# A change to a kernel

A Trainium2 kernel in Tile for eight cores. Each change is traced through the code before it is run; then its result is given, and at the end why.

## The inputs

From the reference program:

~~~python
kernel_name = 'mk_recurrent_d2_jaxref_r8_94a98e'
~~~

The reference program's inputs, by name, type and shape, before any split over the cores:

~~~text
L0_attn_x: bfloat16 [8, 512, 128]
L0_attn_Wq: bfloat16 [128, 128]
L0_attn_Wk: bfloat16 [128, 128]
L0_attn_Wv: bfloat16 [128, 128]
L0_attn_Wo: bfloat16 [128, 128]
L0_ffn_gate_w: bfloat16 [8, 128]
L0_ffn_expert_w: bfloat16 [8, 128, 128]
L1_attn_Wq: bfloat16 [128, 128]
L1_attn_bq: bfloat16 [128]
L1_attn_Wk: bfloat16 [128, 128]
L1_attn_bk: bfloat16 [128]
L1_attn_Wv: bfloat16 [128, 128]
L1_attn_bv: bfloat16 [128]
L1_attn_Wo: bfloat16 [128, 128]
L1_attn_bo: bfloat16 [128]
L1_attn_slopes: bfloat16 [16]
L1_ffn_Wg: bfloat16 [128, 8]
L1_ffn_W1: bfloat16 [8, 128, 256]
L1_ffn_W2: bfloat16 [8, 256, 128]
~~~

## The kernel

This version passes the check below. Lines that stand in the diff are not repeated here, as marked.

~~~python
import numpy as np
import concourse.bass as bass
from concourse import mybir
from concourse.kernels.custom_comms.mesh import tile_mesh_allgather_device
F = mybir.ActivationFunctionType
A = mybir.AluOpType
X = mybir.AxisListType.X
f32 = mybir.dt.float32
f16 = mybir.dt.float16
bf16 = mybir.dt.bfloat16
T = 4
SC = float(1.0 / np.sqrt(8.0))
NEG = -60000.0
def input_shard_spec():
    return {"L0_attn_x": (("core_a", "core_b", "hbm"), None, None)}
def _consts():
    QH = np.zeros((128, 4, 128), np.float32)
    QL, KH, KL = QH.copy(), QH.copy(), QH.copy()
    for g in range(4):
        for i in range(4):
            for r in range(8):
                s = 8 * (4 * g + i) + r
                QH[s, g, 32 * i + r] = 1
                QH[s, g, 32 * i + 8 + r] = 1
                QL[s, g, 32 * i + 16 + r] = 1
                KH[s, g, 32 * i + r] = 1
                KL[s, g, 32 * i + 8 + r] = 1
                KH[s, g, 32 * i + 16 + r] = 1
    ident = np.eye(128, dtype=np.float32)
    i32 = np.tile(np.eye(32, dtype=np.float32), (4, 1))
    MK = np.zeros((32, 4, 128), np.float32)
    MT = np.zeros((32, 4, 128), np.float32)
    n = np.arange(128)
    for c in range(4):
        for p in range(32):
            MT[p, c] = np.where(n > 32 * c + p, NEG, 0)
            MK[p, c] = np.where(32 * c + p > n, NEG, 0)
    perm = np.zeros((128, 128), np.float32)
    perm[n ^ 1, n] = 1
    a16 = np.concatenate([ident, perm], 1).astype(np.float16)
    b16 = np.concatenate([m.reshape(128, 512) for m in (KH, KL, QH, QL)], 1).astype(np.float16)
    c16 = np.concatenate([i32, np.tile(MK.reshape(32, 512), (4, 1)), np.tile(MT.reshape(32, 512), (4, 1))], 1).astype(np.float16)
    inv = 10000.0 ** (-np.arange(4) * 2.0 / 8)
    ang = np.arange(512)[None, :] * np.tile(np.repeat(inv, 2), 16)[:, None]
    sgn = np.tile(np.array([-1.0, 1.0]), 64)[:, None]
    sel2 = np.zeros((128, 36), np.float32)
    for i in range(4):
        for r in range(8):
            sel2[32 * i + r, 8 * i + r] = 1
            sel2[32 * i + 8 + r, 8 * i + r] = 1
        sel2[32 * i + 16, 32 + i] = 1
    pref = np.tile(np.arange(8, 0, -1, dtype=np.float32), (128, 4))
    p32 = np.arange(128) % 32
    onesc = np.stack([p32 == 26, p32 == 27, p32 == 24, p32 == 25], 1).astype(np.float32)
    pos = (((p32 == 24) | (p32 == 25))[:, None] * np.arange(512)[None, :]).astype(np.float32)
    a32 = np.concatenate([ident, onesc], 1).astype(np.float32)
    b32 = np.concatenate([np.cos(ang), sgn * np.sin(ang)], 1).astype(np.float32)
    c32 = np.concatenate([sel2, pref, pos], 1).astype(np.float32)
    return a16, b16, c16, a32, b32, c32
def kernel(tc, ins, outs):
    nc = tc.nc
    pe, dve, act, pool, sp = nc.tensor, nc.vector, nc.scalar, nc.gpsimd, nc.sync
    cs = _consts()
    dc = [nc.inline_tensor(m, name=f"own_const{k}") for k, m in enumerate(cs)]
    from collections import deque
    from contextlib import ExitStack
    with ExitStack() as es:
        cp = es.enter_context(tc.sbuf_pool(name="const", bufs=1))
        wk = es.enter_context(tc.sbuf_pool(name="work", bufs=3))
        pp = es.enter_context(tc.sbuf_pool(name="probs", bufs=12))
        psS = es.enter_context(tc.psum_pool(name="psS", bufs=3))
        psT = es.enter_context(tc.psum_pool(name="psT", bufs=3))
        psH = es.enter_context(tc.psum_pool(name="psH", bufs=1))
# ... lines 74 to 83 stand in the diff
                    sl = [(k, c + j) for j in range(n)]
                    if all(stamp[x] is not None for x in sl):
# ... lines 86 to 107 stand in the diff
        a16, b16, c16, a32, b32, c32 = ct
        wraw = [cp.tile([128, 4, 128], bf16, name=f"wraw{L}") for L in range(2)]
        sp.dma_start(out=x[:, 0, :], in_=xv[:, 0, :])
        act.dma_start(out=a16[:], in_=dc[0][:])
        sp.dma_start(out=wraw[0][:, 1, :], in_=ins["L0_attn_Wk"][:, :])
        act.dma_start(out=wraw[0][:, 0, :], in_=ins["L0_attn_Wq"][:, :])
        sp.dma_start(out=a32[:], in_=dc[3][:])
        act.dma_start(out=b32[:], in_=dc[4][:])
        sp.dma_start(out=wraw[0][:, 2, :], in_=ins["L0_attn_Wv"][:, :])
        sp.dma_start(out=b16[:], in_=dc[1][:])
        sp.dma_start(out=x[:, 1:4, :], in_=xv[:, 1:4, :])
        sp.dma_start(out=c16[:], in_=dc[2][:])
        sp.dma_start(out=wraw[0][:, 3, :], in_=ins["L0_attn_Wo"][:, :])
        ident32 = a32[:, 0:128]
        onesc = a32[:, 128:132]
        sel2 = c32[:, 0:36]
        sel2h = cp.tile([128, 36], f16, name="sel2h")
        pref = c32[:, 36:68].rearrange("p (t e) -> p t e", e=8)
        pos = c32[:, 68:580]
        cosT = b32[:, 0:512]
        sinT = b32[:, 512:1024]
        ident16 = a16[:, 0:128]
        perm16 = a16[:, 128:256]
        KH, KL, QH, QL = [b16[:, 512 * k:512 * k + 512].rearrange("p (g n) -> p g n", g=4) for k in range(4)]
        i32 = c16[:, 0:32]
        MT = c16[:, 544:1056].rearrange("p (c n) -> p c n", c=4)
        MK = c16[:, 32:544].rearrange("p (c n) -> p c n", c=4)
        sp.dma_start(out=c32[:], in_=dc[5][:])
        gw = cp.tile([8, 128], bf16, name="gw")
        sp.dma_start(out=gw[:], in_=ins["L0_ffn_gate_w"][:, :])
        ewraw = cp.tile([128, 8, 128], bf16, name="ewraw")
        sp.dma_start(out=ewraw[:], in_=ins["L0_ffn_expert_w"].rearrange("e f h -> f e h"))
        for k, n in enumerate(("Wq", "Wk", "Wv", "Wo")):
            sp.dma_start(out=wraw[1][:, k, :], in_=ins[f"L1_attn_{n}"][:, :])
        bx = cp.tile([128, 3, 4], bf16, name="bx")
        dve.memset(bx[:], 0.0)
        bor = cp.tile([128, 128], bf16, name="bor")
        dve.memset(bor[:], 0.0)
        sp.dma_start(out=bor[0:1, :], in_=ins["L1_attn_bo"][None, :])
        bvc = cp.tile([128, 1], bf16, name="bvc")
        sp.dma_start(out=bvc[:], in_=ins["L1_attn_bv"][:, None])
        for k, n in enumerate(("bq", "bk")):
            v = ins[f"L1_attn_{n}"].rearrange("(g b r) -> b r g", g=4, b=4)
            for b in range(4):
                sp.dma_start(out=bx[32 * b:32 * b + 8, k, :], in_=v[b])
        sv = ins["L1_attn_slopes"].rearrange("(g b) -> b g", g=4)
        for b in range(4):
            sp.dma_start(out=bx[32 * b + 24:32 * b + 26, 2, :], in_=sv[b].unsqueeze(0).to_broadcast([2, 4]))
        wg = cp.tile([128, 8], bf16, name="wg")
        sp.dma_start(out=wg[:], in_=ins["L1_ffn_Wg"][:, :])
        W1 = cp.tile([128, 8, 256], bf16, name="W1")
        sp.dma_start(out=W1[:], in_=ins["L1_ffn_W1"].rearrange("e d f -> d e f"))
        W2 = cp.tile([128, 8, 2, 128], bf16, name="W2")
        sp.dma_start(out=W2[:], in_=ins["L1_ffn_W2"].rearrange("e (c p) d -> p e c d", p=128))
        act.preload_act_table(F.Exp)
        mhalf = cp.tile([128, 1], f32, name="mhalf")
        dve.memset(mhalf[:], -0.5)
        st8 = {}
        for L in range(2):
            st8[L] = dict(
                hi=cp.tile([128, T, 128], f16, name=f"xnhi{L}"),
                lo=cp.tile([128, T, 128], f16, name=f"xnlo{L}"),
                Qa=cp.tile([128, 4, 512], f16, name=f"Qa{L}"),
                Ka=cp.tile([128, 4, 512], f16, name=f"Ka{L}"),
                VA=cp.tile([128, T, 16, 32], f16, name=f"VA{L}"),
                g2=cp.tile([128, T, 128], f32, name=f"g2{L}"),
                CB=cp.tile([128, 32, 128], f16, name=f"CB{L}"),
                XM=cp.tile([128, 8, T, 128], f16, name=f"XM{L}"),
                cd=dr.tile([32, 128], f16, name=f"cd{L}"),
            )
        s0, s1 = st8[0], st8[1]
        x1 = cp.tile([128, T, 128], f32, name="x1")
        x2 = cp.tile([128, T, 128], bf16, name="x2")
        HC = cp.tile([128, 16, 512], f16, name="HC")
        wT = [cp.tile([128, 5, 128], bf16, name=f"wT{L}") for L in range(2)]
# ... lines 183 to 215 stand in the diff
                slh = cp.tile([128, 4], f16, name="slh")
                pool.tensor_copy(slh[:], sl32[:])
                pool.tensor_tensor(out=sl32[:], in0=sl32[:], in1=slh[:], op=A.subtract)
                pool.tensor_scalar(out=sl32[:], in0=sl32[:], scalar1=onesc[:, 3:4], scalar2=None, op0=A.mult)
                sh = cp.tile([128, 4], f32, name="sh")
# ... lines 221 to 245 stand in the diff
            dve.bn_stats(out=st[:], in_=xin)
            mv = wk.tile([128, 2], f32, name="mv")
            dve.bn_aggr(out=mv[:], in_=st[:])
            ve = wk.tile([128, 1], f32, name="ve")
# ... lines 250 to 335 stand in the diff
        def st_ops(n):
            L, t, half = units[n // 8]
            gl, b = n % 8 // 4, n % 4
            Ka, Q2 = st8[L]["Ka"], Q2s[n // 8]
            g = half * 2 + gl
            nj = t + 1 if L == 0 else T
            rg = slice(32 * b, 32 * b + 32)
            ST = psT.tile([128, 512], f32, tag="T", name="ST")
            ops, masks = [], []
            for j in range(nj):
                ops.append((ST[:, j * 128:(j + 1) * 128], Ka[rg, g, j * 128:(j + 1) * 128], Q2[rg, gl, :], True, not (L == 0 and j == t), b))
            if L == 0:
                for c in range(4):
                    masks.append((ST[:, t * 128 + 32 * c:t * 128 + 32 * c + 32], MT[rg, c, :], i32[rg, :], False, c == 3, b))
            return ST, nj * 128, ops, masks
        def s_ops(i):
            L, t, half = units[i // 8]
            gl, b = i % 8 // 4, i % 4
            if i % 8 == 0:
                Ms[i // 8] = Mt[i // 8 % NM]
            W = (t + 1) * 128 if L == 0 else 512
            g = half * 2 + gl
            rg = slice(32 * b, 32 * b + 32)
            S = psS.tile([128, 512], f32, tag="S", name="S")
            ops = [(S[:, :W], st8[L]["Qa"][rg, g, t * 128:t * 128 + 128], st8[L]["Ka"][rg, g, 0:W], True, L == 1, b)]
            masks = []
            if L == 0:
# ... lines 363 to 368 stand in the diff
            for k in range(max(len(sts), len(ss))):
                a = sts[k] if k < len(sts) else (None, 0, [], [])
                b = ss[k] if k < len(ss) else (None, 0, [], [])
                seq = a[2][:1] + b[2] + a[2][1:]
                for c in range(4):
# ... lines 374 to 417 stand in the diff
            dve.tensor_tensor(
# ... lines 419 to 440 stand in the diff
                dve.tensor_tensor(out=s[:], in0=ps, in1=cbias[:], op=A.add)
                dve.tensor_tensor(out=s[:], in0=s[:], in1=g2, op=A.mult)
                dve.tensor_tensor(out=x2[:, t, :], in0=s[:], in1=x1[:, t, :], op=A.add)
# ... lines 444 to 451 stand in the diff
            dve.tensor_reduce(out=mx[:, :n], in_=gs, axis=X, op=A.max)
            eq = wk.tile([128, T, 8], f32, name="eq")
            dve.tensor_tensor(out=eq[:, :n], in0=gs, in1=bc(mx[:, :n]), op=A.is_equal)
            dve.tensor_tensor(out=eq[:, :n], in0=eq[:, :n], in1=pref[:, :n], op=A.mult)
            m2 = wk.tile([128, T], f32, name="m2")
            dve.tensor_reduce(out=m2[:, :n], in_=eq[:, :n], axis=X, op=A.max)
# ... lines 458 to 546 stand in the diff
            w2 = wk.tile([128, T], f32, name="w2")
            dve.tensor_tensor(out=w2[:, :n], in0=ee[:, :n], in1=w1[:, :n], op=A.mult)
            cc = wk.tile([128, T, 8], f32, name="cc")
# ... lines 550 to 710 stand in the diff
~~~

## The check

Each version is built for the chip and then run in the instruction-level simulator with its race detector on. The run must end, and the outputs must be finite and agree with the reference within bounds. A version can fail by a data race, a semaphore race, a deadlock, NaN or inf, wrong values, a read of memory that it has not written, or a refusal by the build. The simulator fills memory that was never written with NaN and refuses most reads of bytes that still belong to an earlier tile. Tile gives a tile its slot at its first write; tiles of one tag take their slots in the order in which the code first writes them, while other ready work may be reordered; a deadlock over slots is found when the kernel is built.

## Change 1, to the kernel above

~~~diff
--- before.py
+++ after.py
@@ -74,10 +74,20 @@
         dr = es.enter_context(tc.tile_pool(name="dr", bufs=1, space=bass.MemoryType.DRAM))
         def mm(out, lhsT, rhs, start, stop, **kw):
             return pe.matmul(out, lhsT, rhs, start=start, stop=stop, skip_group_check=True, **kw)
+        V = {"PE": 0.0, "ACT": 0.0, "DVE": 0.0, "Pool": 0.0}
+        HOP = 0.22
+        def use(e, cost, *deps):
+            V[e] = max([V[e]] + [d + HOP for d in deps]) + cost
+            return V[e]
+        def A_(n, *deps):
+            return use("ACT", 0.055 + 0.00083 * n, *deps)
+        def D_(n, *deps):
+            return use("DVE", 0.07 + 0.00104 * n, *deps)
+        def P_(k, *deps):
+            return use("PE", 0.107 * k, *deps)
         HB = [psH.tile([128, 4, 128], f32, name=f"HB{k}") for k in range(2)]
-        stamp = {(k, c): 8 * 0 + c for k in range(2) for c in range(4)}
-        clock = [100]
-        def grab(n=1):
+        stamp = {(k, c): 0.0 for k in range(2) for c in range(4)}
+        def peek(n):
             best = None
             for k in range(2):
                 for c in range(0, 4, n):
@@ -86,22 +96,17 @@
                         age = max(stamp[x] for x in sl)
                         if best is None or age < best[0]:
                             best = (age, sl)
-            if best is None:
-                return None
+            return best
+        def grab(n):
+            best = peek(n)
             for x in best[1]:
                 stamp[x] = None
             k, c = best[1][0]
+            V["PE"] = max(V["PE"], best[0] + HOP)
             return HB[k][:, c:c + n, :].rearrange("p c n -> p (c n)"), best[1]
-        def alloc(n=1):
-            while True:
-                r = grab(n)
-                if r is not None:
-                    return r
-                yield
-        def free(h):
-            clock[0] += 1
+        def free(h, t):
             for x in h:
-                stamp[x] = clock[0]
+                stamp[x] = t
         x = cp.tile([128, T, 128], bf16, name="x")
         xv = ins["L0_attn_x"][0].rearrange("(t p) d -> p t d", p=128)
         ct = [cp.tile(list(m.shape), f32 if k >= 3 else f16, name=f"cst{k}") for k, m in enumerate(cs)]
@@ -183,33 +188,35 @@
         woT = [cp.tile([128, 128], f32 if L == 0 else bf16, name=f"woT{L}") for L in range(2)]
         wx = cp.tile([128, 2, 16, 32], bf16, name="wx")
         QB = cp.tile([128, 4], f32, name="QB")
-        KC = cp.tile([128, 4, 512], f32, name="KC")
+        kb = cp.tile([128, 4], f32, name="kb")
         cbias = cp.tile([128, 128], f32, name="cbias")
         NM = 4
         Mt = [cp.tile([128, 4, 32], f16, name=f"Mt{k}") for k in range(NM)]
         for k in range(NM):
             dve.memset(Mt[k][:], 0.0)
         mi = [0]
-        def weights(L):
+        def weights(L, t0):
             for k, dst in ((1, 0), (0, 2)):
-                ps, h = yield from alloc(2)
+                ps, h = yield (2, t0)
                 mm(ps[:, 0:128], wraw[L][:, k, :], ident16, True, True)
                 if L == 0:
                     mm(ps[:, 128:256], wraw[L][:, k, :], perm16, True, True)
-                yield
+                p = P_(2 - L)
                 if L == 0:
                     act.copy(wT[0][:, dst:dst + 2, :], ps.rearrange("p (k n) -> p k n", k=2))
                 else:
                     act.copy(wx[:, dst // 2, :, 0:8], ps[:, 0:128].rearrange("p (h r) -> p h r", r=8))
-                free(h)
-            ps, h = yield from alloc(2)
+                r = A_(256 >> L, p)
+                free(h, r)
+            done[f"wqk{L}"] = r
+            ps, h = yield (2, t0)
             mm(ps[:, 0:128], wraw[L][:, 2, :], ident16, True, True)
             mm(ps[:, 128:256], wraw[L][:, 3, :], ident16, True, True)
-            yield
+            p = P_(2)
             act.copy(wT[L][:, 4, :], ps[:, 0:128])
             act.mul(woT[L][:], ps[:, 128:256], 0.5)
-            free(h)
-            yield
+            r = A_(300, p)
+            free(h, r)
             if L == 1:
                 sl32 = cp.tile([128, 4], f32, name="sl32")
                 pool.tensor_scalar(out=sl32[:], in0=bx[:, 2, :], scalar1=float(np.sqrt(8.0)), scalar2=None, op0=A.mult)
@@ -221,25 +228,20 @@
                 pool.tensor_scalar(out=sh[:], in0=slh[:], scalar1=onesc[:, 2:3], scalar2=None, op0=A.mult)
                 pool.tensor_tensor(out=QB[:], in0=sh[:], in1=sl32[:], op=A.add)
                 pool.tensor_tensor(out=QB[:], in0=QB[:], in1=bx[:, 0, :], op=A.add)
-                kb = cp.tile([128, 4], f32, name="kb")
                 pool.tensor_tensor(out=kb[:].rearrange("p (a c) -> p a c", c=2), in0=bx[:, 1, :].rearrange("p (a c) -> p a c", c=2), in1=onesc[:, 0:2].unsqueeze(1).to_broadcast([128, 2, 2]), op=A.add)
-                for g in range(4):
-                    for t in range(T):
-                        pool.tensor_scalar(out=KC[:, g, t * 128:(t + 1) * 128], in0=pos[:, t * 128:(t + 1) * 128], scalar1=kb[:, g:g + 1], scalar2=None, op0=A.add)
-                        if t % 2:
-                            yield
                 bvB = cp.tile([128, 128], bf16, name="bvB")
                 pool.tensor_copy(bvB[:], bvc[:].to_broadcast([128, 128]))
                 hal = cp.tile([128, 128], bf16, name="hal")
                 pool.memset(hal[:], 0.5)
-                yield
-                ps, h = yield from alloc()
+                q = use("Pool", 2.5)
+                ps, h = yield (1, max(q, r))
                 mm(ps, bvB[:], woT[1][:], True, False)
                 mm(ps, hal[:], bor[:], False, True)
-                yield
                 dve.tensor_copy(cbias[:], ps)
-                free(h)
-        def ln_T(L, t):
+                r = D_(128, P_(2))
+                free(h, r)
+            return r
+        def ln_T(L, t, t0):
             xin = (x if L == 0 else x1)[:, t, :]
             s = st8[L]
             st = wk.tile([128, 6], f32, name="st")
@@ -250,86 +252,100 @@
             dve.tensor_scalar(out=ve[:], in0=mv[:, 1:2], scalar1=1e-5, scalar2=None, op0=A.add)
             rs = wk.tile([128, 1], f32, name="rs")
             pool.tensor_tensor(out=rs[:], in0=ve[:], in1=mhalf[:], op=A.pow)
-            yield
+            r = use("DVE", 0.45, t0 - HOP)
+            r = use("Pool", 0.5, r)
             xn = wk.tile([128, 128], f32, name="xn")
             dve.tensor_scalar(out=xn[:], in0=xin, scalar1=mv[:, 0:1], scalar2=rs[:], op0=A.subtract, op1=A.mult)
-            yield
-            ps, h = yield from alloc()
+            r = max(V["DVE"], r + HOP) + 0.25
+            V["DVE"] += 0.25
+            ps, h = yield (1, r)
             pe.transpose(ps, xn[:], ident32)
-            yield
             act.copy(s["hi"][:, t, :], ps)
+            r = A_(128, P_(2))
+            done[f"hi{L}{t}"] = r
             dve.tensor_tensor(out=s["lo"][:, t, :], in0=ps, in1=s["hi"][:, t, :], op=A.subtract)
-            free(h)
-            yield
+            r = D_(128, r)
+            free(h, r)
+            return r
         def v_part(L, t):
             s = st8[L]
-            ps, h = yield from alloc()
+            ps, h = yield (1, done[f"n{L}{t}"])
             mm(ps, s["hi"][:, t, :], wT[L][:, 4, :], True, L == 1)
             if L == 0:
                 mm(ps, s["lo"][:, t, :], wT[L][:, 4, :], False, True)
-            yield
+            p = P_(2 - L)
             vp = ps.rearrange("p (h r) -> p h r", r=8)
             act.copy(s["VA"][:, t, :, 0:8], vp)
+            r = A_(128, p)
             if L == 0:
                 dve.tensor_tensor(out=s["VA"][:, t, :, 8:16], in0=vp, in1=s["VA"][:, t, :, 0:8], op=A.subtract)
-            free(h)
+                r = D_(128, r)
+            free(h, r)
+            return r
         def qk0(t, k, fast):
             s = s0
             sl = slice(t * 128, t * 128 + 128)
             w = 2 if k == 0 else 0
-            ps, h = yield from alloc(2)
+            ps, h = yield (2, max(done[f"n0{t}"], done["wqk0"]))
             for c in range(2):
                 o = ps[:, c * 128:(c + 1) * 128]
                 mm(o, wT[0][:, w + c, :], s["hi"][:, t, :], True, False)
                 mm(o, wT[0][:, w + c, :], s["lo"][:, t, :], False, True)
-            yield
-            eng = dve if fast else pool
+            p = P_(4)
+            eng, en, ec = (dve, "DVE", 0.2) if fast else (pool, "Pool", 0.4)
             hi = wk.tile([128, 128], f16, name="qkhi")
             lo = wk.tile([128, 128], f16, name="qklo")
             ta = wk.tile([128, 128], f32, name="ta")
             tb = wk.tile([128, 128], f32, name="tb")
             dve.tensor_tensor(out=ta[:], in0=ps[:, 0:128], in1=cosT[:, sl], op=A.mult)
             dve.tensor_tensor(out=tb[:], in0=ps[:, 128:256], in1=sinT[:, sl], op=A.mult)
-            free(h)
+            r = D_(260, p)
+            free(h, r)
             eng.tensor_tensor(out=ta[:], in0=ta[:], in1=tb[:], op=A.add)
-            yield
+            r = use(en, ec, r)
             act.copy(hi[:], ta[:])
+            r = A_(170, r)
             eng.tensor_tensor(out=lo[:], in0=ta[:], in1=hi[:], op=A.subtract)
-            yield
+            r = use(en, ec, r)
             H, Lo = (QH, QL) if k == 0 else (KH, KL)
             for half in range(2):
-                ps, h = yield from alloc(2)
+                ps, h = yield (2, r)
                 for i in range(2):
                     g = half * 2 + i
                     o = ps[:, i * 128:(i + 1) * 128]
                     mm(o, H[:, g, :], hi[:], True, False)
                     mm(o, Lo[:, g, :], lo[:], False, True)
-                yield
+                p = P_(4)
                 pv = ps.rearrange("p (g n) -> p g n", g=2)
                 if k == 0:
                     act.copy(s["Qa"][:, half * 2:half * 2 + 2, sl], pv)
+                    f = A_(256, p)
                 else:
                     for i in range(2):
                         act.activation(s["Ka"][:, half * 2 + i, sl], pv[:, i, :], F.Identity, bias=onesc[:, i:i + 1])
-                free(h)
+                    f = A_(540, p)
+                free(h, f)
+            return f
         def qk1(t, k):
             s = s1
             sl = slice(t * 128, t * 128 + 128)
             for half in range(2):
-                ps, h = yield from alloc(2)
+                ps, h = yield (2, done[f"hi1{t}"])
                 for i in range(2):
                     g = half * 2 + i
                     mm(ps[:, i * 128:(i + 1) * 128], wx[:, 1 - k, 4 * g:4 * g + 4, :].rearrange("p b r -> p (b r)"), s["hi"][:, t, :], True, True)
-                yield
-                gs = slice(half * 2, half * 2 + 2)
-                pv = ps.rearrange("p (g n) -> p g n", g=2)
-                if k == 1:
-                    dve.tensor_tensor(out=s["Ka"][:, gs, sl], in0=pv, in1=KC[:, gs, sl], op=A.add)
-                else:
-                    for i in range(2):
-                        g = half * 2 + i
-                        act.activation(s["Qa"][:, g, sl], pv[:, i, :], F.Identity, bias=QB[:, g:g + 1])
-                free(h)
+                p = P_(2)
+                for i in range(2):
+                    g = half * 2 + i
+                    o = ps[:, i * 128:(i + 1) * 128]
+                    if k == 1:
+                        dve.scalar_tensor_tensor(out=s["Ka"][:, g, sl], in0=o, scalar=kb[:, g:g + 1], in1=pos[:, sl], op0=A.add, op1=A.add)
+                        r = D_(128, p)
+                    else:
+                        act.activation(s["Qa"][:, g, sl], o, F.Identity, bias=QB[:, g:g + 1])
+                        r = A_(250, p)
+                free(h, r)
+            return r
         units = [(L, t, half) for L in range(2) for t in range(T) for half in range(2)]
         NH = 8 * len(units)
         Ms, Q2s, Osb, Ps, Ons = {}, {}, {}, {}, {}
@@ -363,6 +379,8 @@
                 for c in range(4):
                     masks.append((S[:, t * 128 + 32 * c:t * 128 + 32 * c + 32], MK[rg, c, :], i32[rg, :], False, c == 3, b))
             return S, W, ops, masks
+        exp_t, tbank, sbank = {}, [0.0] * 3, [0.0] * 3
+        red_t = {}
         def slot(ns, iz):
             sts = [st_ops(n) for n in ns]
             ss = [s_ops(i) for i in iz]
@@ -374,44 +392,57 @@
                     seq += a[3][c:c + 1] + b[3][c:c + 1]
                 for o, l, r, sta, sto, bb in seq:
                     mm(o, l, r, sta, sto, tile_position=(32 * bb, 0))
+                w = max(a[1], b[1]) * 0.00083 + (0.11 if a[3] or b[3] else 0) + (0.1 if k == 0 else -0.6 * min(512, max(a[1], b[1])) * 0.00083)
+                bk = ([tbank[0]] if a[1] else []) + ([sbank[0]] if b[1] else [])
+                p = use("PE", w, *bk)
                 if k < len(ss):
                     i = iz[k]
                     dve.tensor_reduce(out=Ms[i // 8][:, i % 4, 26 + i % 8 // 4:27 + i % 8 // 4], in_=b[0][:, :b[1]], axis=X, op=A.max, negate=True)
+                    sbank.pop(0)
+                    sbank.append(D_(b[1], p))
+                    red_t[i] = sbank[-1]
                 if k < len(sts):
                     P = pp.tile([128, 512], f16, name="P")
                     act.activation(P[:, :a[1]], a[0][:, :a[1]], F.Exp, scale=SC)
                     Ps[ns[k]] = P
+                    tbank.pop(0)
+                    tbank.append(A_(a[1], p))
+                    exp_t[ns[k]] = tbank[-1]
         def q2_gen(u):
             L, t, half = units[u]
-            ps, h = yield from alloc()
+            ps, h = yield (1, max(red_t[8 * u + k] for k in range(8)))
             mm(ps, Ms[u][:].rearrange("p a b -> p (a b)"), ident16, True, True)
-            yield
+            p = P_(1)
             Q2 = wk.tile([128, 2, 128], f16, name="Q2")
             dve.tensor_tensor(out=Q2[:], in0=ps.unsqueeze(1).to_broadcast([128, 2, 128]), in1=st8[L]["Qa"][:, half * 2:half * 2 + 2, t * 128:t * 128 + 128], op=A.add)
             Q2s[u] = Q2
-            free(h)
-        def pv_group(n, O):
+            r = D_(256, p)
+            free(h, r)
+            return r
+        def pv_gen(n):
             u = n // 8
             L, t, half = units[u]
-            g = half * 2 + n % 8 // 4
+            gl = n % 8 // 4
+            g = half * 2 + gl
             nj = t + 1 if L == 0 else T
             VA = st8[L]["VA"]
+            O, h = yield (1, max(exp_t[n - b] for b in range(4)))
             for j in range(nj):
                 for b in range(4):
                     mm(O[32 * b:32 * b + 32, :], VA[:, j, g * 4 + b, :], Ps[n - 3 + b][:, j * 128:(j + 1) * 128], j == 0, j == nj - 1, tile_position=(0, 32 * b))
-        def evac_o(u, gl, O, h):
-            L = units[u][0]
+            p = P_(nj + 1)
             if gl == 0:
                 Osb[u] = wk.tile([128, 2, 128], f32 if L == 0 else f16, name=f"Osb{L}")
             act.copy(Osb[u][:, gl, :], O)
-            free(h)
+            r = A_(128, p)
+            free(h, r)
+            return r
         def norm(u, On):
             L, t, half = units[u]
-            yield
-            ot, h = yield from alloc()
+            ot, h = yield (1, max(done[f"O{u}0"], done[f"O{u}1"]))
             for gl in range(2):
                 mm(ot[:, gl * 36:gl * 36 + 36], Osb[u][:, gl, :], sel2 if L == 0 else sel2h, True, True)
-            yield
+            p = P_(7 if L == 0 else 2)
             ov = ot[:, 0:72].rearrange("p (g c) -> p g c", c=36)
             rD = wk.tile([128, 2, 4], f32, name="rD")
             dve.reciprocal(rD[:], ov[:, :, 32:36])
@@ -419,22 +450,23 @@
                 out=On[:, half * 64:half * 64 + 64].rearrange("p (g i r) -> p g i r", g=2, r=8),
                 in0=ov[:, :, 0:32].rearrange("p g (i r) -> p g i r", r=8),
                 in1=rD[:].unsqueeze(3).to_broadcast([128, 2, 4, 8]), op=A.mult)
-            free(h)
-            yield
+            r = D_(220, p)
+            free(h, r)
+            return r
         def post(L, t, On):
-            ps, h = yield from alloc()
+            u = L * 8 + t * 2
+            ps, h = yield (1, max(done[f"o{u}"], done[f"o{u + 1}"]))
             if L == 0:
                 pe.transpose(ps, On[:], ident32)
             else:
                 mm(ps, On[:], ident16, True, True)
-            yield
             OT = wk.tile([128, 128], f32 if L == 0 else f16, name=f"OT{L}")
             act.copy(OT[:], ps)
-            free(h)
-            yield
-            ps, h = yield from alloc()
+            r = A_(128, P_(2))
+            free(h, r)
+            ps, h = yield (1, r)
             mm(ps, OT[:], woT[L][:], True, True)
-            yield
+            p = P_(4 if L == 0 else 1)
             s = wk.tile([128, 128], f32, name="s")
             g2 = st8[L]["g2"][:, t, :]
             if L == 1:
@@ -444,8 +476,9 @@
             else:
                 dve.tensor_tensor(out=s[:], in0=ps, in1=g2, op=A.mult)
                 dve.tensor_tensor(out=x1[:, t, :], in0=s[:], in1=x[:, t, :], op=A.add)
-            free(h)
-            yield
+            r = D_(128, p)
+            free(h, r)
+            return D_(128, r)
         def top1(gs, n):
             bc = lambda ap: ap.unsqueeze(2).to_broadcast([128, n, 8])
             mx = wk.tile([128, T], f32, name="mx")
@@ -458,89 +491,87 @@
             oh = wk.tile([128, T, 8], f32, name="oh")
             dve.tensor_tensor(out=oh[:, :n], in0=eq[:, :n], in1=bc(m2[:, :n]), op=A.is_equal)
             return mx, oh
-        def spread(L, oh, t0, n):
+        def spread(L, oh, t0, n, r):
             s = st8[L]
-            ps, h = yield from alloc()
+            ps, h = yield (1, r)
             pe.transpose(ps[:8 * n, :], oh[:, :n].rearrange("p t e -> p (t e)"), ident32)
-            yield
             cT = wk.tile([32, 128], f16, name="cT")
             dve.tensor_copy(cT[:8 * n, :], ps[:8 * n, :])
-            free(h)
-            r = slice(8 * t0, 8 * t0 + 8 * n)
-            sp.dma_start(out=s["cd"][r], in_=cT[:8 * n, :])
-            sp.dma_start(out=s["CB"][:, r], in_=s["cd"][r].unsqueeze(0).to_broadcast([128, 8 * n, 128]))
-            yield
+            r = D_(128, P_(2))
+            free(h, r)
+            rows = slice(8 * t0, 8 * t0 + 8 * n)
+            sp.dma_start(out=s["cd"][rows], in_=cT[:8 * n, :])
+            sp.dma_start(out=s["CB"][:, rows], in_=s["cd"][rows].unsqueeze(0).to_broadcast([128, 8 * n, 128]))
+            r += 8.0
             cbv = s["CB"][:].rearrange("p (t e) n -> p t e n", e=8)
+            xm = []
             for e in range(8):
                 pool.tensor_tensor(out=s["XM"][:, e, t0:t0 + n], in0=s["hi"][:, t0:t0 + n], in1=cbv[:, t0:t0 + n, e, :], op=A.mult)
-                yield
+                r += 0.1 + 0.26 * n
+                xm.append(r)
+            return xm
         def gate(L, w, t0, n):
             s = st8[L]
-            ps, h = yield from alloc()
+            ps, h = yield (1, max(done[f"n{L}{t}"] for t in range(t0, t0 + n)))
             for t in range(t0, t0 + n):
                 o = ps[:, (t - t0) * 8:(t - t0) * 8 + 8]
                 mm(o, s["hi"][:, t, :], w, True, False)
                 mm(o, s["lo"][:, t, :], w, False, True)
-            return ps[:, 0:8 * n].rearrange("p (t e) -> p t e", e=8), h
-        def silu2(L, t, y, h):
+            return ps[:, 0:8 * n].rearrange("p (t e) -> p t e", e=8), h, P_(n)
+        def silu2(L, t, y, h, p):
             s = st8[L]
             th = wk.tile([128, 128], f32, name="th")
             act.activation(th[:], y, F.Tanh, scale=0.5)
-            yield
             dve.scalar_tensor_tensor(out=s["g2"][:, t, :], in0=th[:], scalar=1.0, in1=y, op0=A.add, op1=A.mult)
-            free(h)
-            yield
+            r = D_(128, A_(128, p))
+            free(h, r)
+            return r
         ewT = cp.tile([128, 8, 128], bf16, name="ewT")
         gwT = cp.tile([128, 8], bf16, name="gwT")
+        xm_t = {}
         def ffn0():
-            ps, h = yield from alloc()
+            ps, h = yield (1, 12.0)
             mm(ps[:, 0:8], gw[:, :], ident16[0:8, 0:8], True, True)
-            yield
             dve.tensor_copy(gwT[:], ps[:, 0:8])
-            free(h)
-            yield
-            gs, h = yield from gate(0, gwT[:], 0, T)
-            yield
+            free(h, D_(8, P_(1)))
+            gs, h, p = yield from gate(0, gwT[:], 0, T)
             mx, oh = top1(gs, T)
-            free(h)
-            yield
-            yield from spread(0, oh, 0, T)
+            r = use("DVE", 0.6, p)
+            free(h, r)
+            xm_t[0] = yield from spread(0, oh, 0, T, r)
+            return r
         def ewt():
             for q in range(4):
-                ps, h = yield from alloc(2)
+                ps, h = yield (2, 14.0)
                 for e in range(2):
                     mm(ps[:, e * 128:(e + 1) * 128], ewraw[:, q * 2 + e, :], ident16, True, True)
-                yield
                 act.copy(ewT[:, q * 2:q * 2 + 2, :], ps.rearrange("p (e n) -> p e n", e=2))
-                free(h)
+                r = A_(256, P_(2))
+                free(h, r)
+            return r
         def ffn0_y(t):
-            y, h = yield from alloc()
+            y, h = yield (1, max(xm_t[0]))
             mm(y, s0["hi"][:, t, :], ident16, True, False)
             mm(y, s0["lo"][:, t, :], ident16, False, False)
             for e in range(8):
                 mm(y, s0["XM"][:, e, t, :], ewT[:, e, :], False, e == 7)
-            yield
-            yield from silu2(0, t, y, h)
+            return silu2(0, t, y, h, P_(10))
         def ffn1(t0, n):
-            gp, h = yield from gate(1, wg[:], t0, n)
-            yield
+            gp, h, p = yield from gate(1, wg[:], t0, n)
             bc = lambda ap: ap.unsqueeze(2).to_broadcast([128, n, 8])
             gs = wk.tile([128, T, 8], f32, name="gs")
             gs = gs[:, :n]
             dve.tensor_copy(gs, gp)
-            free(h)
+            free(h, D_(30, p))
             m1, oh1 = top1(gs, n)
-            yield
             gs2 = wk.tile([128, T, 8], f32, name="gs2")
             gs2 = gs2[:, :n]
             dve.scalar_tensor_tensor(out=gs2, in0=oh1[:, :n], scalar=-1e30, in1=gs, op0=A.mult, op1=A.add)
             m2, oh2 = top1(gs2, n)
             dd = wk.tile([128, T], f32, name="dd")
             dve.tensor_tensor(out=dd[:, :n], in0=m2[:, :n], in1=m1[:, :n], op=A.subtract)
-            yield
             ee = wk.tile([128, T], f32, name="ee")
             act.activation(ee[:, :n], dd[:, :n], F.Exp)
-            yield
             w1 = wk.tile([128, T], f32, name="w1")
             dve.tensor_scalar(out=w1[:, :n], in0=ee[:, :n], scalar1=1.0, scalar2=None, op0=A.add)
             dve.reciprocal(w1[:, :n], w1[:, :n])
@@ -550,161 +581,157 @@
             dve.tensor_tensor(out=oh1[:, :n], in0=oh1[:, :n], in1=bc(w1[:, :n]), op=A.mult)
             dve.tensor_tensor(out=oh2[:, :n], in0=oh2[:, :n], in1=bc(w2[:, :n]), op=A.mult)
             dve.tensor_tensor(out=cc[:, :n], in0=oh1[:, :n], in1=oh2[:, :n], op=A.add)
-            yield
-            yield from spread(1, cc, t0, n)
-        def ffn1_z(t0, n, ks):
-            for k in ks:
+            r = use("DVE", 2.0)
+            xm_t[1, t0] = yield from spread(1, cc, t0, n, r + 1.0)
+            return r
+        def ffn1_z(t0, n):
+            w = 2 if n == 2 else 1
+            for k in range(16):
                 e, c = k // 2, k % 2
-                ps, h = yield from alloc(2 if n == 2 else 1)
+                ps, h = yield (w, xm_t[1, 0 if t0 < 3 else 3][e])
                 mm(ps, W1[:, e, c * 128:(c + 1) * 128], s1["XM"][:, e, t0:t0 + n].rearrange("p t n -> p (t n)"), True, True)
-                yield
                 act.activation(HC[:, k, t0 * 128:(t0 + n) * 128], ps, F.Relu)
-                free(h)
+                r = A_(128 * n, P_(n))
+                free(h, r)
+            return r
         def ffn1_y(t):
-            y, h = yield from alloc()
+            y, h = yield (1, max(done[k] for k in (("zc",) if t == 3 else ("za", "zb"))))
             for k in range(16):
                 mm(y, HC[:, k, t * 128:(t + 1) * 128], W2[:, k // 2, k % 2, :], k == 0, k == 15)
-            yield
-            yield from silu2(1, t, y, h)
+            return silu2(1, t, y, h, P_(16))
         def send(t0, n):
             ev = cp.tile([128, 8, n * 128], bf16, name=f"every{t0}")
             tile_mesh_allgather_device(tc, ev[:], x2[:, t0:t0 + n, :].rearrange("p t d -> p (t d)"), "R p f -> S p R f", replica_groups=[list(range(8))])
             for t in range(n):
                 sp.dma_start(out=outs[0].rearrange("r (t p) d -> p t r d", p=128)[:, t0 + t], in_=ev[:, :, t * 128:(t + 1) * 128])
-            yield
-        NL = 8
-        lanes = [deque() for _ in range(NL)]
-        done = set()
-        def add(lane, key, gen, *waits):
-            def g():
-                for w in waits:
-                    while w not in done:
-                        yield
-                yield from gen
-                done.add(key)
-            lanes[lane].append(g())
-        def tick():
-            for lane in lanes:
-                while lane:
-                    try:
-                        next(lane[0])
-                        break
-                    except StopIteration:
-                        lane.popleft()
-        def need(*keys):
-            for _ in range(1000):
-                if all(k in done for k in keys):
-                    return
-                tick()
-            raise RuntimeError(keys)
-        def run(*gens):
-            for gen in gens:
-                for _ in gen:
-                    pass
+        done = {}
+        INF = 1e9
+        tasks = []
+        class Task:
+            def __init__(self, key, make, waits, bias):
+                self.key, self.make, self.waits, self.bias, self.gen, self.req = key, make, waits, bias, None, None
+            def advance(self, val=None):
+                try:
+                    if self.gen is None:
+                        self.gen = self.make()
+                        self.req = next(self.gen)
+                    else:
+                        self.req = self.gen.send(val)
+                except StopIteration as e:
+                    done[self.key] = e.value
+                    tasks.remove(self)
+                    finished(self.key)
+            def ready(self):
+                if self.gen is None:
+                    if not all(w in done for w in self.waits):
+                        return INF
+                    self.advance()
+                n, t = self.req
+                b = peek(n)
+                return INF if b is None else max(t, b[0]) + HOP
+            def go(self):
+                self.advance(grab(self.req[0]))
+        def add(key, make, *waits, bias=0.0):
+            tasks.append(Task(key, make, waits, bias))
+        def finished(key):
+            if key[0] == "O" and key[-1] == "1":
+                u = int(key[1:-1])
+                L, t, half = units[u]
+                if half == 0:
+                    Ons[L, t] = wk.tile([128, 128], f32 if L == 0 else f16, name=f"On{L}", bufs=4)
+                On = Ons[L, t]
+                add(f"o{u}", lambda: norm(u, On), f"O{u}0", bias=CH)
+                if half == 1:
+                    add(f"p{L}{t}", lambda: post(L, t, On), f"o{u - 1}", f"o{u}", f"y{L}{t}", bias=CH)
+                    if L == 0:
+                        add(f"n1{t}", lambda: ln_T(1, t, done[f"p0{t}"]), f"p0{t}", bias=CH)
+                        add(f"k1{t}", lambda: qk1(t, 1), f"hi1{t}", "w1", bias=CH)
+                        add(f"q1{t}", lambda: qk1(t, 0), f"hi1{t}", "w1", bias=CH)
+                        add(f"v1{t}", lambda: v_part(1, t), f"n1{t}", "w1", bias=CH)
+            if key == "p12":
+                send(0, 3)
+            if key == "p13":
+                send(3, 1)
+        CH, PVB, SLB, FIL = -3.0, -1.0, -1.0, 2.0
+        LEAD = 16
+        pos_ = {"n": 0, "s": 0, "q2": 0}
+        def s_ready():
+            i = pos_["s"]
+            if i >= NH or i >= pos_["n"] + LEAD:
+                return None
+            L, t, half = units[i // 8]
+            ks = [f"{k}0{t}" for k in "qk"] if L == 0 else [f"q1{t}"] + [f"k1{j}" for j in range(T)]
+            if not all(k in done for k in ks):
+                return None
+            return max([done[k] for k in ks] + [sbank[0]]) + HOP
+        def t_ready():
+            n = pos_["n"]
+            if n >= NH or f"Q{n // 8}" not in done:
+                return None
+            L, t, half = units[n // 8]
+            return max(done[f"Q{n // 8}"], tbank[0]) + HOP
+        def attn(now):
+            ts, ss = t_ready(), s_ready()
+            if ts is None and ss is None:
+                return None
+            both = [v for v in (ts, ss) if v is not None]
+            first = max(now, min(both))
+            useT = ts is not None and ts <= first + 0.25
+            useS = ss is not None and ss <= first + 0.25
+            return max(([ts] if useT else []) + ([ss] if useS else [])), useT, useS
+        def attn_go(useT, useS):
+            ns = [pos_["n"], pos_["n"] + 1] if useT else []
+            iz = [pos_["s"], pos_["s"] + 1] if useS else []
+            slot(ns, iz)
+            pos_["n"] += len(ns)
+            pos_["s"] += len(iz)
+            if iz and iz[-1] % 8 == 7:
+                u = iz[-1] // 8
+                add(f"Q{u}", lambda: q2_gen(u), bias=-5.0)
+            if ns and ns[-1] % 4 == 3:
+                m = ns[-1]
+                L, t, half = units[m // 8]
+                add(f"O{m // 8}{m % 8 // 4}", lambda: pv_gen(m), *[f"v{L}{j}" for j in range(t + 1 if L == 0 else T)], bias=PVB)
         E = mybir.EngineType
-        LEAD = 10
         for L in range(2):
             pool.memset(st8[L]["VA"][:].rearrange("p t h r -> p (t h r)").bitcast(f32), 0.0)
             pool.memset(st8[L]["VA"][:, :, :, 16:17], 1.0)
         pool.memset(wx[:].rearrange("p k h r -> p (k h r)").bitcast(f32), 0.0)
-        head = es.enter_context(ExitStack())
-        head.enter_context(tc.manual_schedule(engines={E.PE, E.DVE}))
-        add(0, "n00", ln_T(0, 0))
-        add(1, "w0", weights(0))
-        need("n00", "w0")
-        add(0, "k00", qk0(0, 1, True))
-        add(1, "q00", qk0(0, 0, True))
-        need("k00", "q00")
-        head.close()
+        dve.tensor_copy(sel2h[:], sel2)
         es.enter_context(tc.manual_schedule(engines={E.PE}))
-        add(2, "v00", v_part(0, 0))
-        for t in range(1, 4):
-            add(t, f"n0{t}", ln_T(0, t), *([f"q0{t - 1}"] if t > 1 else []))
-            add(t, f"k0{t}", qk0(t, 1, False))
-            add(t, f"q0{t}", qk0(t, 0, False))
-            add(t, f"v0{t}", v_part(0, t))
-        add(4, "e0", ewt(), "v01")
-        add(4, "w1", weights(1))
-        add(5, "f0", ffn0(), "n03")
-        for t in range(4):
-            add(5, f"y0{t}", ffn0_y(t), "e0")
-        dve.tensor_copy(sel2h[:], sel2)
-        add(5, "f1a", ffn1(0, 3), "n12")
-        add(4, "za", ffn1_z(0, 2, range(0, 16, 1)), "f1a")
-        add(5, "zb", ffn1_z(2, 1, range(0, 16, 1)), "f1a")
-        add(4, "y10", ffn1_y(0), "za", "zb")
-        add(4, "y11", ffn1_y(1))
-        add(5, "f1b", ffn1(3, 1), "n13")
-        add(5, "y12", ffn1_y(2), "za", "zb")
-        add(5, "zc", ffn1_z(3, 1, range(0, 16, 1)))
-        add(5, "y13", ffn1_y(3))
-        def finish_unit(u):
-            L, t, half = units[u]
-            if half == 0:
-                Ons[L, t] = wk.tile([128, 128], f32 if L == 0 else f16, name=f"On{L}")
-            add(0, f"o{u}", norm(u, Ons[L, t]))
-            if half == 1:
-                add(6, f"p{L}{t}", post(L, t, Ons[L, t]), f"o{u}", f"y{L}{t}")
-                if L == 0:
-                    add(6, f"n1{t}", ln_T(1, t))
-                    add(6, f"k1{t}", qk1(t, 1), "w1")
-                    add(7, f"q1{t}", qk1(t, 0), f"n1{t}", "w1")
-                    add(7, f"v1{t}", v_part(1, t))
-                elif t == 2:
-                    add(7, "send", send(0, 3), "p12")
-        si = [0]
-        def s_next(limit):
-            r = []
-            while len(r) < 2 and si[0] < min(limit, NH):
-                L, t, half = units[si[0] // 8]
-                if L == 0:
-                    need(f"q0{t}", f"k0{t}")
-                elif not all(f"{k}1{j}" in done for k in "qk" for j in range(T)):
-                    break
-                r.append(si[0])
-                si[0] += 1
-            return r
-        q2n = [0]
-        def q2_try():
-            while q2n[0] < len(units) and si[0] >= 8 * q2n[0] + 8:
-                add(0, f"Q{q2n[0]}", q2_gen(q2n[0]))
-                q2n[0] += 1
-        pend, evq = deque(), deque()
-        def flush(n):
-            while evq and evq[0][0] <= n - 2:
-                _, m, O, h = evq.popleft()
-                evac_o(m // 8, m % 8 // 4, O, h)
-                if m % 8 == 7:
-                    finish_unit(m // 8)
-            while pend and pend[0] <= n - 2:
-                r = grab()
-                if r is None:
-                    return
-                m = pend.popleft()
-                need(*[f"v{units[m // 8][0]}{j}" for j in range(units[m // 8][1] + 1 if units[m // 8][0] == 0 else T)])
-                pv_group(m, r[0])
-                evq.append((n, m, *r))
-        def drain(n):
-            k = 0
-            while pend or evq:
-                flush(n + 99 * k)
-                k += 1
-                tick()
-        for n in range(0, NH, 2):
-            if n == 64:
-                drain(n)
-                need(*[f"{k}13" for k in "qk"])
-            while si[0] < n + LEAD and n in (0, 64):
-                slot([], s_next(n + LEAD))
-                tick()
-                q2_try()
-            need(f"Q{n // 8}")
-            slot([n, n + 1], s_next(n + LEAD + 2))
-            flush(n)
-            if n % 4 == 2:
-                pend.append(n + 1)
-            tick()
-            q2_try()
-        drain(NH)
-        need("send", "p13")
-        run(send(3, 1))
+        add("w0", lambda: weights(0, 3.0), bias=-9.0)
+        for t in range(T):
+            add(f"n0{t}", lambda t=t: ln_T(0, t, 2.5 if t == 0 else 6.0), bias=-8.0)
+            add(f"k0{t}", lambda t=t: qk0(t, 1, t == 0), f"n0{t}", "wqk0", *([f"k0{t - 1}"] if t else []), bias=CH)
+            add(f"q0{t}", lambda t=t: qk0(t, 0, t == 0), f"n0{t}", "wqk0", *([f"k0{t - 1}"] if t else []), bias=CH)
+            add(f"v0{t}", lambda t=t: v_part(0, t), f"n0{t}", "w0", *([f"k0{t - 1}"] if t else []), bias=-1.0)
+            add(f"y0{t}", lambda t=t: ffn0_y(t), "f0", "e0", bias=0.0)
+            add(f"y1{t}", lambda t=t: ffn1_y(t), *(("zc",) if t == 3 else ("za", "zb")), bias=FIL)
+        add("f0", ffn0, *[f"n0{t}" for t in range(T)], "q01", bias=0.0)
+        add("e0", ewt, "q01", bias=FIL)
+        add("w1", lambda: weights(1, 16.0), "q02", bias=FIL)
+        add("f1a", lambda: ffn1(0, 3), "n10", "n11", "n12", bias=-1.0)
+        add("f1b", lambda: ffn1(3, 1), "n13", bias=-1.0)
+        add("za", lambda: ffn1_z(0, 2), "f1a", bias=FIL)
+        add("zb", lambda: ffn1_z(2, 1), "f1a", bias=FIL)
+        add("zc", lambda: ffn1_z(3, 1), "f1b", bias=FIL)
+        while tasks or pos_["n"] < NH:
+            now = V["PE"]
+            best = None
+            for tk in list(tasks):
+                r = tk.ready()
+                if r < INF:
+                    c = (0 if r <= now + 0.05 else 1, (r + tk.bias) if r <= now + 0.05 else r, tk)
+                    if best is None or c[:2] < best[:2]:
+                        best = c
+            a = attn(now)
+            if a is not None:
+                r = a[0]
+                c = (0 if r <= now + 0.05 else 1, (r + SLB) if r <= now + 0.05 else r, None)
+                if best is None or c[:2] < best[:2]:
+                    best = c
+            assert best is not None, [(k.key, k.waits) for k in tasks]
+            if best[2] is None:
+                attn_go(a[1], a[2])
+            else:
+                best[2].go()
~~~

### Trace

1. Hunks in order.
- HB allocator: virtual clock `V`, `use/A_/D_/P_`; `alloc` goes, `grab` remains and `peek` is new; `free(h, t)` stamps a time. Touches the eight [128,128] quarters of `HB0/HB1`.
- `weights`: requests become `yield (n, t)`; `KC` goes, `kb` is declared earlier; `done["wqk{L}"]` is set midway.
- `ln_T`, `v_part`, `qk0`, `qk1`: fewer yields. In `qk1`, K is now `scalar_tensor_tensor` with `kb` and `pos`.
- `slot`: model times only. `q2_gen`, `pv_gen` (merging two helpers), `norm`, `post` become requesters.
- `spread`, `gate`, `silu2`, FFN code: same operations, new returns. `send` is a plain function.
- The lanes become `Task` objects and a greedy picker; `LEAD` 10 to 16; `On` gets `bufs=4`; the manual schedule covers PE only, from the start.

2. Can `peek` return None and `grab` subscript it? A quarter is taken only in `go`, followed at once by `send`. Every body calls `free` before its next yield: `ffn1` frees after `tensor_copy(gs, gp)`, `ffn0` after `top1`, the `ffn*_y` bodies through `silu2`. All eight stamps are numbers at each `peek`. Closed.

3. Accumulation in shared banks. A group is now emitted without a yield between its matmuls. `qk0` finishes o(c=0), start then stop, before o(c=1) starts. The Trainium skill says a starting matmul clears written bits, not data, over bank × quadrants, so finished neighbours keep their values. `pv_gen` interleaves four b, but each writes partitions 32b to 32b+31, a separate quadrant. Closed, and stricter than the lanes were.

4. Keys and closures. `finished` on "O101" gives u = 10; u, L, t, On are local to each call, so lambdas bind correctly. `attn_go` binds u and m per call; the start-up loop uses `t=t`. `post` computes u = 8L+2t, matching `units`. `wqk0`, `hi0t` and `hi1t` are put in `done` inside generators before anyone reads them. `silu2` has no yield left, so `return silu2(...)` returns a number. `spread` renames its slice `rows`, leaving r a time. Closed.

5. New operand check. `dve.scalar_tensor_tensor(out=Ka, in0=o, scalar=kb[:, g:g+1], in1=pos[:, sl])` has one PSUM tensor input, within the limit the Trainium skill gives for VectorE; `kb`, `pos` and the output start at partition 0. `kb` is written by Pool in `weights(1)`, and `k1t` waits "w1". The value is ps + kb + pos, where `KC` held kb + pos. Closed.

6. `ln_T` emits code before its first yield, and `ready()` advances any task whose waits hold. n00 to n03 have no waits, so four `xn` writes are traced before any transpose, with three slots. Does xn[3] deadlock? It needs xn[0] released by the n00 transpose. That transpose needs only xn[0], a free quarter and earlier PE work; DVE is not manually ordered, so xn[3] holds up nothing else. PE order: n00 is ready near 4.1 model µs, n01 from 6.0 on, n03 last. The transpose that frees the slot precedes the one that needs it. `mv` and `rs` slots free through xn[0], also earlier. Closed.

7. `qk0` tags with three slots. `k0t` and `q0t` wait for `k0{t-1}`, so usually q0{t-1}, k0t and q0t are in flight, three. A fourth `qkhi` would wait on stage-two matmuls of the oldest, whose request time is earlier; of the HB readers' tiles, `ta` frees through `lo` and `tb` through the add, not through PE. Closed.

8. `probs`, twelve slots, `psT` three banks. A deadlock needs ST of head 4g+15 to precede PV group g on PE. T is ready at exp(n−3)+0.22, PV at exp(4g+3)+0.22, with equal bias −1. At n = 4g+8, exp(4g+5) is later than exp(4g+3), so PV goes first, provided the V tiles are done. v00 waits n00 and w0, both early; v13 waits n13 with bias −3, and layer-1 scores wait for k13 too. An old free quarter among eight keeps bank age from delaying PV long. Groups trail by a few heads, not twelve.

9. Q2 and `Mt` with `LEAD` 16. Starting S heads 8u+6 needs n ≥ 8u−8 after even rounding, so units through u−2 are finished; at most three Q2 tiles live. `Mt[u%4]` is rewritten for unit u+4 only once n ≥ 8u+18, after `Q{u}`. Closed.

10. `Osb` (three) frees in `norm`, which carries bias −3 and an earlier time than units three later. `On` has four slots for four t, each layer its own tag, so a late `y0t` cannot starve it. `OT` would need four posts between their two halves; each second half is due under a microsecond after the first, ahead of new ones.

11. Does `send(0, 3)`, fired by "p12" alone, read `x2[:, 0:2]` before it is written? y10, y11, y12 share time and bias; strict `<` keeps list order, so y10 is first. p10's request comes from older units and has bias −3, so p10 and p11 finish before p12. `send(3, 1)` reads only t = 3. Not enforced by a key, but ordered by the times.

12. Initial writes: `wx`, `VA`, `sel2h` and `Mt` are all written before the task loop. SBUF: `KC` frees 8 KiB per partition against small extra `On` slots. Removing DVE from the manual head leaves its order to tracked dependencies.

13. No certain fault stands. The riskiest points are slot cycles through the greedy PE order and the `send` read in step 11; the former is held by "max(t, b[0]) + HOP", which keeps older consumers ahead, the latter by list order in the tie. The picker's numbers were not run in full, and that is the residual risk. The forecast is a pass.

Verdict before the run: it passes the check (chance of passing: 77 in 100).

### Result

The version passed the check.

## Why change 1 passed

A near version deadlocked:

~~~text
concourse.bass_interp.DeadlockException: Deadlock detected!
Tile On1_3180 (needed by I-3213, InstTensorTensor from kernel.py::449) is waiting for a slot of tag 'On1' (without tag= or offset=, a tile's tag is its name) of pool 'work' (bufs=3); all of that tag's slots are held by On1_2376, On1_2651, On1_2902.
If the tiles on a line above must be live at the same time, raise bufs= for their tag or give some of them another tag.
Core 0, ins I-3216, InstMatmult from kernel.py::76 deadlocked waiting for instruction I-3213, InstTensorTensor from kernel.py::449 to complete in instruction I-3216
[cut]
~~~

From that version to this one:

~~~diff
--- before.py
+++ after.py
@@ -639,5 +639,5 @@
                 L, t, half = units[u]
                 if half == 0:
-                    Ons[L, t] = wk.tile([128, 128], f32 if L == 0 else f16, name=f"On{L}")
+                    Ons[L, t] = wk.tile([128, 128], f32 if L == 0 else f16, name=f"On{L}", bufs=4)
                 On = Ons[L, t]
                 add(f"o{u}", lambda: norm(u, On), f"O{u}0", bias=CH)
~~~

The easiest place to break is the tag of the normalised attention output. `norm` first writes `On`, and only `post` frees it, but `post` waits on `f"y{L}{t}"`. For layer 1 and t below 3 that key lies behind `f1a`, sixteen steps each of `za` and `zb`, and `ffn1_y`; all of these but `f1a` carry bias `FIL`. The picker can therefore put `norm` for a fourth `t` on PE's fixed order before any earlier `post`.

The near version shows it. With `bufs=3`, On1_3180, needed by the `tensor_tensor` I-3213, found all slots held by On1_2376, On1_2651 and On1_2902. The PE matmul I-3216 waited for I-3213. PE keeps its written order, so the `post` reads that would free a slot likely stood behind I-3216; the message does not name them.

The only differing line, `name=f"On{L}", bufs=4`, gives each layer one slot for each of its T = 4 tiles, since On0 and On1 are separate tags. No `On` write then waits for a slot, however late `post` comes. The rule, that a tile waits while its tag's slots are held, comes from the message.

The earlier kernel also had three slots. There, likely, the round-robin `tick()` advanced the FFN lanes beside attention, so a `post` came in time.

On a chip. No chip run of this version is shown, and a pass in the simulator leaves that open.

The trace in hindsight. Step 10 decided it: "four slots for four t, each layer its own tag" is exactly the line that separates the two versions, though the recorded starvation is in On1, so the late key is y1t rather than y0t.

Step 13 is false where it says slot cycles are held by "max(t, b[0]) + HOP", "which keeps older consumers ahead": in the near version, with that same line, three older On1 tiles stayed held and the build deadlocked. The slot count holds it.

Step 3's "stricter than the lanes were" is false too, though harmless: in the removed lines the yields stand before and after each group of matmuls, never inside one, so the lanes emitted each group whole as well.

Steps 7, 8 and 10 on `qkhi`, P, `Osb` and `OT` rested on estimated picker order; "under a microsecond" holds only if the model's ACT clock is not backlogged. The pass settles those doubts, and the `x2` order of step 11, for this build.

To carry over. When a greedy picker fixes the order of one engine, compare each tag's `bufs` with how many tiles can be written before the first one's last reader, especially where that reader waits on low-priority work as `post` does on `y1t`.
